# A change to a kernel

A Trainium2 kernel in raw Bass. Each change is traced through the code before it is run; then its result is given, and at the end why.

## The inputs

The reference program's inputs, by name, type and shape:

~~~text
x: float32 [2, 1024, 256]
ctx_1024: float32 [2, 77, 256]
mask_Bx1xSxS2_bk1: bool [2, 1, 1024, 77]
mask_Bx1xSxS2_ik1: int32 [2, 1, 1024, 77]
mask_BxSxS2_ik1: int32 [2, 1024, 77]
mask_BxS2_bf1: bool [2, 77]
L0_xattn_Wq: float32 [256, 256]
L0_xattn_bq: float32 [256]
L0_xattn_Wk: float32 [256, 256]
L0_xattn_bk: float32 [256]
L0_xattn_Wv: float32 [256, 256]
L0_xattn_bv: float32 [256]
L0_xattn_Wo: float32 [256, 256]
L0_xattn_bo: float32 [256]
L0_ffn_gate_w: float32 [8, 256]
L0_ffn_gate_b: float32 [8]
L0_ffn_expert_w: float32 [8, 256, 256]
L0_ffn_expert_b: float32 [8, 256]
L1_xattn_wq: float32 [256, 256]
L1_xattn_wk: float32 [256, 256]
L1_xattn_wv: float32 [256, 256]
L1_xattn_wo: float32 [256, 256]
L1_xattn_bo: float32 [256]
L1_ffn_rhs: float32 [256, 256]
L2_xattn_gamma: float32 [256]
L2_xattn_beta: float32 [256]
L2_ffn_gate_weight: float32 [8, 256]
L2_ffn_e_score_correction_bias: float32 [8]
L2_ffn_gate_proj: float32 [8, 128, 256]
L2_ffn_up_proj: float32 [8, 128, 256]
L2_ffn_down_proj: float32 [8, 256, 128]
L3_xattn_Wq: float32 [256, 1024]
L3_xattn_Wk: float32 [256, 256]
L3_xattn_Wv: float32 [256, 256]
L3_xattn_Wo: float32 [1024, 256]
L3_xattn_rel_pos_bias: float32 [16, 768]
L3_ffn_router_w: float32 [256, 8]
L3_ffn_router_b: float32 [8]
L3_ffn_w1: float32 [8, 256, 1024]
L3_ffn_b1: float32 [8, 1024]
L3_ffn_w2: float32 [8, 1024, 256]
L3_ffn_b2: float32 [8, 256]
L3_ffn_ow1: float32 [256, 1024]
L3_ffn_ob1: float32 [1024]
L3_ffn_ow2: float32 [1024, 256]
L3_ffn_ob2: float32 [256]
~~~

## The kernel

This version passes the check below. Parts that the changes do not touch are left out, as marked.

~~~python
import numpy as np
import concourse.bass as bass
from concourse import mybir
from contextlib import ExitStack
F32 = mybir.dt.float32
F32R = mybir.dt.float32r
BF16 = mybir.dt.bfloat16
I32 = mybir.dt.int32
U8 = mybir.dt.uint8
ALU = mybir.AluOpType
ACT = mybir.ActivationFunctionType
AX = mybir.AxisListType
# ... lines 13 to 15 left out
D = 256
CL = 77
HC = 8 * CL
QC = 4 * CL
NEG = -float(2 ** 50)
MAGIC = 12582912.0
NJ = 23
# ... lines 23 to 43 left out
class Lane:
# ... lines 45 to 47 left out
    def wait(self, *toks):
        for k in toks:
            if k is None:
                continue
            if isinstance(k, list):
                self.wait(*k)
                continue
            self.box.held.setdefault(self, []).append(k)
    def put(self, cost, fn, counter=None, late=0.0):
        tok = Token() if counter is not None else None
        self.box.ops.append((self, self.box.held.pop(self, []), cost, fn, counter, tok, late))
        return tok
# ... lines 60 to 66 left out
    def commit(self, op):
        _, waits, cost, fn, counter, tok, late = op
        start = self.t
        for k in waits:
            start = max(start, k.t)
            if self.seen.get(k.sem, 0) < k.v:
                self.seen[k.sem] = k.v
                self.prog.append((0, k.sem, k.v))
        self.t = start + cost
        if counter is None:
            self.prog.append((1, fn, None, 0))
        else:
            tok.sem, tok.v, inc = counter()
            tok.t = self.t + late
            self.prog.append((1, fn, tok.sem, inc))
# ... lines 82 to 89 left out
class Ring:
    def __init__(self, n):
        self.q = [(i, []) for i in range(n)]
    def get(self):
        while not self.q:
            yield
        return self.q.pop(0)
    def free(self, i, *toks):
        self.q.append((i, list(toks)))
    def after(self, *toks):
        self.q = [(i, t + list(toks)) for i, t in self.q]
def bc(ap, dims):
    return bass.AP(tensor=ap.tensor, offset=ap.offset, ap=[list(ap.ap[0])] + [list(d) for d in dims])
def build_model(nc, I, out, last=8):
    ctx = ExitStack()
    with ctx:
# ... lines 106 to 110 left out
        PE, AC, DV, PO, SP = (Lane(sem(n), box) for n in ("pe", "act", "dve", "pool", "sp"))
        ps = ctx.enter_context(nc.psum_tensor("ps", [P, 8, 512], F32))
# ... lines 113 to 143 left out
        SLOT = sb("SLOT", [P, 2, 2, 8], I32)
        EIDF = sb("EIDF", [P, 2, 24])
        EID = sb("EID", [P, 2, 24], I32)
        CNT3 = sb("CNT3", [1, 12], I32)
        ST = sb("ST", [P, 4, 24])
        SM = sb("SM", [P, 4, 32])
        SMI = sb("SMI", [P, 4, 4], I32)
# ... lines 151 to 171 left out
        xs_d = [nc.dram_tensor(f"xs{b}", [NJ * P, D], F32, kind="Internal").ap() for b in range(2)]
        ys_d = [nc.dram_tensor(f"ys{b}", [NJ * P, D], F32, kind="Internal").ap() for b in range(2)]
# ... lines 174 to 177 left out
        T = {}
        counts = {}
        dsem = {}
        def arrives(key):
            if key not in dsem:
                dsem[key] = sem("d_" + key)
            def counter():
                counts[key] = counts.get(key, 0) + 16
                return dsem[key], counts[key], 16
            return counter
        def dma(lane, key, o, i, cost=650.0, late=2000.0, **kw):
            n = 1
# ... lines 190 to 195 stand in the diff
                yield
            return T[key]
        tok = None
        for g in range(4):
            T["x", 0, g] = dma(SP, f"x{g}", X[:, 4 * g:4 * g + 4, :], I["x"][4 * g:4 * g + 4].rearrange("t p d -> p t d"))
            if g == 0:
                dma(SP, "cst", CST[:, :], I["cst"])
                dma(SP, "cst", IDN[:, :], I["idn"])
# ... lines 204 to 229 left out
        MKI = YB[0:CL, :, :].rearrange("p s d -> p (s d)").bitcast(I32)[:, 0:512]
# ... lines 231 to 234 left out
        dma(SP, "cst2", UB_F := XS[:, 0, 0:128], I["umat"])
        dma(SP, "cst2", ROPE[:, :, :, :], I["rope"])
        dma(SP, "cst2", GB[:, 0:8], I["gb0"].partition_broadcast(P))
        dma(SP, "cst2", GB[:, 8:16], I["cb2"].partition_broadcast(P))
        dma(SP, "cst2", GB[:, 16:24], I["rb3"].partition_broadcast(P))
        dma(SP, "cst2", GBET[:, 0, :], I["gamma"].partition_broadcast(P))
        dma(SP, "cst2", GBET[:, 1, :], I["beta"].partition_broadcast(P))
        for k, n in enumerate(("gw0", "gw2", "rw3")):
            dma(SP, "cst2", GW[:, k], I[n].rearrange("(k p) e -> p k e", p=P))
        dma(SP, "cst2", B1[:, :, :], I["b1"])
        dma(SP, "cst2", CN[0:CL, 0, 0:D], I["ctx"][0])
        T["cst2"] = dma(SP, "cst2", CN[0:CL, 1, 0:D], I["ctx"][1])
# ... lines 247 to 264 left out
        def act(o, i, fn, n, **kw):
            return AC.do(60 + n / 1.2, lambda e: e.activation(o, i, fn, **kw))
        def tt(o, a, b_, op, n):
            return DV.do(65 + n / 0.96, lambda e: e.tensor_tensor(o, a, b_, op=op))
        def ts(o, a, s1, s2, op0, op1, n):
            return DV.do(65 + n / 0.96, lambda e: e.tensor_scalar(o, a, s1, s2, op0=op0, op1=op1)) if op1 is not None else \
                DV.do(65 + n / 0.96, lambda e: e.tensor_scalar(o, a, s1, None, op0=op0))
        def stt(o, a, s, b_, op0, op1, n):
            return DV.do(65 + n / 0.96, lambda e: e.scalar_tensor_tensor(o, a, s, b_, op0=op0, op1=op1))
# ... lines 274 to 279 left out
        def pts(o, a, s1, s2, op0, op1, n):
            return PO.do(200 + n / 1.2, lambda e: e.tensor_scalar(o, a, s1, s2, op0=op0, op1=op1))
        def ptt(o, a, b_, op, n):
            return PO.do(150 + 2.5 * n / 1.2, lambda e: e.tensor_tensor(o, a, b_, op=op))
        def consts():
# ... lines 285 to 287 left out
            for k, (d, n) in enumerate(((xs_d[0], NJ * 2 * P), (xs_d[1], NJ * 2 * P), (xs3_d, NS3 * 2))):
# ... lines 289 to 311 left out
            T["mk", 0] = ts(MK[:, 0, :], MKU, NEG, None, ALU.mult, None, 2048)
# ... lines 313 to 317 left out
            DV.wait(T["cst2"])
            T["cst2b"] = vcopy(UB[:, :], UB_F, P)
            rXS.after(T["cst2b"])
            T["cts"] = ts(CTS[:, :, :, :], CT[:, :, :, :], 1.0 / 16, None, ALU.mult, None, 308)
            yield
        def ln4(src, toks, dst, wfree):
            s, fr = yield from rST.get()
            DV.wait(fr, toks)
            sm = SM[:, s]
            for i in range(4):
                a = DV.do(335, lambda e, i=i: e.bn_stats(ST[:, s, 6 * i:6 * i + 6], src[:, i, :]))
            yield
            DV.wait(a)
            for i in range(4):
                a = DV.do(75, lambda e, i=i: e.bn_aggr(sm[:, 2 * i:2 * i + 2], ST[:, s, 6 * i:6 * i + 6]))
            yield
# ... lines 334 to 364 stand in the diff
        xfree = {}
        def xn_chunk(b, c, layer):
            t0 = 8 * b + 4 * c
            toks = []
            if layer == 0:
                toks.append((yield from need("x", 0, 2 * b + c)))
            else:
                for t in range(t0, t0 + 4):
                    toks.append((yield from need("x", layer, t)))
            k = yield from ln4(X[:, t0:t0 + 4, :], toks, XN[:, t0:t0 + 4, :], xfree.get((b, c), []))
            T["xn", layer, b, c] = k
            return k
        def xn_turn(b, c, k):
            t0 = 8 * b + 4 * c
            s, fr = yield from rXNT.get()
            done, pt = [], []
            for i in range(2):
                g, gf = yield from gen.get()
                PE.wait(gf, k)
                for j in range(2):
                    for h in range(2):
                        p = tr(bank(g, 128, off=128 * (2 * j + h)), XN[:, t0 + 2 * i + j, 128 * h:128 * h + 128], mark=(j + h == 2))
                AC.wait(fr, p)
                o = XNT[:, s, :, 256 * i:256 * i + 256].rearrange("p h (j n) -> p j h n", j=2)
                done.append(act(o, bank(g).rearrange("p (j h n) -> p j h n", j=2, h=2), ACT.Copy, 512))
                gen.free(g, done[-1])
                pt.append(p)
# ... lines 392 to 394 left out
        def kv01(l, b):
            yield from need("sel")
            w = WA[l]
            for h in range(2):
# ... lines 399 to 404 left out
                if l == 0:
                    a = ts(kt, bank(g, CL), KB[:, h:h + 1], None, ALU.add, None, CL)
# ... lines 407 to 420 left out
            AC.wait(p, T.get(("va", b)), T["sel"])
# ... lines 422 to 441 left out
        def lnq01(l, b, c):
            k = yield from xn_chunk(b, c, 2 * l)
            s, done, pt = yield from xn_turn(b, c, k)
            xfree[b, c] = pt
            q, fr = yield from rQT.get()
            w = WA[l]
            a = []
            for h in range(2):
                g, gf = yield from gen.get()
                PE.wait(gf, done, (yield from need(f"w{l}", 2)))
                for k in range(2):
                    p = mm(bank(g), w[:, 2, k, 128 * h:128 * h + 128], XNT[:, s, k, :], k == 0, k == 1, 512, mark=k == 1)
                AC.wait(p, fr)
                if l == 0:
                    AC.wait(T["vec"])
                    a.append(act(QT[:, q, h, :], bank(g), ACT.Identity, 512, bias=QB[:, h:h + 1]))
                else:
                    a.append(act(QT[:, q, h, :], bank(g), ACT.Copy, 512))
                gen.free(g, a[-1])
                yield
            rXNT.free(s, p)
            T["q", l, b, c] = (q, a)
            T["quse", l, b, c] = []
        def softmax(sl, mask):
            m, fr = yield from rMX.get()
            src = ps[:, 2 * sl:2 * sl + 2, 0:QC].rearrange("p j (h c) -> p j h c", c=CL)
            DV.wait(mask, fr)
            a = red(MX[:, m, :].rearrange("p (j h) -> p j h", j=2), src, ALU.max, HC)
# ... lines 470 to 472 left out
            a = tt(PB[:, e, 0:HC].rearrange("p (j h c) -> p j h c", j=2, c=CL), src, bc(MX[:, m, 0:1], [[4, 2], [1, 4], [0, CL]]), ALU.subtract, HC)
# ... lines 474 to 476 left out
            AC.wait(a)
# ... lines 478 to 480 left out
        def turn(e, tok):
            u, uf = yield from rPT.get()
            g, gf = yield from gen.get()
            PE.wait(gf, tok)
            for j in range(4):
                p = tr(bank(g, 128, off=128 * j), PB[:, e, 128 * j:128 * j + 128], mark=j == 3)
            AC.wait(uf, p)
            a1 = act(PT[:, u, 0:512], bank(g), ACT.Copy, 512)
            gen.free(g, a1)
            yield
            g, gf = yield from gen.get()
            PE.wait(gf)
            p = tr(bank(g, 128), PB[:, e, 512:640], mark=True)
            rPB.free(e, p)
            DV.wait(uf, p)
            a2 = vcopy(PT[:, u, 512:640], bank(g, 128), 128)
# ... lines 497 to 504 stand in the diff
            mk = yield from need("mk", l)
            if h == 0:
                o, of = yield from rATT.get()
                T["att", l, t] = o
            else:
                o, of = (yield from need("att", l, t)), []
            sl, sf = yield from sco.get()
            PE.wait(sf, T["sel"], mk, qa, kx)
            for j in range(2):
                mm(ps[:, 2 * sl + j, 0:QC], MK[:, l, 128 * t:128 * t + 128], SELB[:, :], True, False, QC, "b")
                p = mm(ps[:, 2 * sl + j, 0:QC], QT[64 * j:64 * j + 64, q, h, 128 * i:128 * i + 128], KX[l][64 * j:64 * j + 64, b, h, :], False, True, QC, mark=j == 1)
            T["quse", l, b, c].append(p)
            if len(T["quse", l, b, c]) == 8:
                rQT.free(q, *T["quse", l, b, c])
            yield
            e, tok = yield from softmax(sl, p)
            u, toks = yield from turn(e, tok)
            vx = yield from need("vx", l, b, h)
            g, gf = yield from gen.get()
            PE.wait(gf, toks, vx, T["cst2b"])
            mm(bank(g, 136), OB[96:97, :], ZROW, True, False, 136, "b")
            for j in range(5):
                n = 17 * BLKN[j]
                p = mm(bank(g, n, off=17 * BLK0[j]), PT[:, u, 128 * j:128 * j + 128], VX[l][:, b, h, j, 0:n], False, j == 4, n, mark=j == 4)
            rPT.free(u, p)
            yield
            r, rf = yield from rREC.get()
            o17 = bank(g, 136).rearrange("p (h d) -> p h d", h=8)
            DV.wait(p, rf)
            a = recip(REC[:, r, :], bc(bank(g, 1, off=16), [[17, 8]]), 8)
            DV.wait(a, of)
            a = tt(ATT[:, o, 128 * h:128 * h + 128].rearrange("p (h d) -> p h d", h=8), o17[:, :, 0:16], bc(REC[:, r, 0:1], [[1, 8], [0, 16]]), ALU.mult, 128)
            rREC.free(r, a)
            gen.free(g, a)
            T["atth", l, t, h] = a
            yield
        def tail01(l, t):
            a0 = yield from need("atth", l, t, 0)
            a1 = yield from need("atth", l, t, 1)
            o = T["att", l, t]
            u, uf = yield from rOT.get()
            g, gf = yield from gen.get()
            PE.wait(gf, a0, a1)
            tr(bank(g, 128), ATT[:, o, 0:128])
            p = tr(bank(g, 128, off=128), ATT[:, o, 128:256], mark=True)
            rATT.free(o, p)
            AC.wait(p, uf)
            a = act(OT[:, u, :, :].rearrange("p k n -> p (k n)"), bank(g, 256), ACT.Copy, 256)
            gen.free(g, a)
            yield
            g, gf = yield from gen.get()
            w = WA[l]
            PE.wait(gf, a, (yield from need(f"w{l}", 3)), T["br", 0])
            for k in range(2):
                mm(bank(g, D), OT[:, u, k, :], w[:, 3, k, :], k == 0, False, D)
            p = mm(bank(g, D), ONES[:, :], BR[:, 2304 + 256 * l:2560 + 256 * l], False, True, D, "r", mark=True)
            rOT.free(u, p)
            T["w1use" if l else "w0use", t] = p
            yield
            DV.wait(p)
            a = tt(X[:, t, :], X[:, t, :], bank(g, D), ALU.add, D)
            gen.free(g, a)
            T["x", 2 * l + 1, t] = a
            yield
        def first_max(v, oh, tmp, m, n, idx, tok, g=8):
            DV.wait(tok)
# ... lines 571 to 586 left out
        def RV_SCR(m, g):
            return bass.AP(tensor=m.tensor, offset=m.offset + 8, ap=[list(m.ap[0]), [1, g]])
        def r8(b, k):
            return RT[:, b, k, :].rearrange("p (t e) -> p t e", e=8)
        def logits(b, layer, wi, bias):
            outs = []
            for c in range(2):
                k = yield from xn_chunk(b, c, layer)
                s, done, pt = yield from xn_turn(b, c, k)
                g, gf = yield from gen.get()
                PE.wait(gf, done, T["cst2"])
# ... lines 598 to 602 left out
                DV.wait(p, T.get(("lgfree", b)), T["cst2"])
                o = LG[:, b, 4 * c:4 * c + 4, :]
                src = bank(g, 32).rearrange("p (t e) -> p t e", e=8)
                if bias is None:
                    a = vcopy(o, src, 32)
                else:
                    a = tt(o, src, bc(GB[:, bias:bias + 1], [[0, 4], [1, 8]]), ALU.add, 32)
                gen.free(g, a)
                outs.append(a)
                yield
            return outs
        def dispatch(b, layer, oh1, oh2, tok):
            DV.wait(tok, T.get(("mbfree", b)))
# ... lines 616 to 643 left out
            a = stt(pos, bc(first, [[0, 8], [1, 8]]), 128.0, bank(g, 64).rearrange("p (t e) -> p t e", e=8), ALU.mult, ALU.add, 64)
# ... lines 645 to 659 left out
            a = tt(t3, bc(end[0:1, :], [[0, NJ], [1, 8]]), cst(C_END, [[8, NJ], [1, 8]], 1), ALU.is_le, NJ * 8)
            DV.wait(a)
            yield
            a = red(EIDF[0:1, b, 0:NJ], t3, ALU.add, NJ * 8)
            DV.wait(a, T.get(("eidfree", b)))
            yield
            T["eid", layer, b] = ts(EID[0:1, b, 0:NJ], EIDF[0:1, b, 0:NJ], 7.0, None, ALU.min, None, NJ)
            yield
            PO.wait(sl, T["zero", b], T.get(("xsfree", b)), T["xn", layer, b, 0], T["xn", layer, b, 1])
# ... lines 669 to 673 left out
            T["xs", layer, b] = sc
            for c in range(2):
                xfree[b, c] = xfree[b, c] + [sc]
        def XST_E(b):
            return RT[0:1, b, 2:5, :].rearrange("p k n -> p (k n)")[:, 0:8 * NJ].rearrange("p (j e) -> p j e", e=8)
        def scatter(b, dst, src, idx):
            return PO.put(1040, lambda e: e.indirect_dma_start(out=dst[:, :], out_offset=bass.IndirectOffsetOnAxis(ap=idx, axis=0), in_=src, in_offset=None), arrives(f"sc{b}"), 2400)
        def gather(key, src, dst, idx):
            return PO.put(1040, lambda e: e.indirect_dma_start(out=dst, out_offset=None, in_=src[:, :], in_offset=bass.IndirectOffsetOnAxis(ap=idx, axis=0)), arrives(key), 2400)
        def route0(b):
            lg = yield from logits(b, 1, 0, 0)
            l8 = LG[:, b]
            rv = lambda k: RV[:, b, k, :]
            a = yield from first_max(l8, r8(b, 0), r8(b, 8), rv(0), 8, C_IDX, lg)
            DV.wait(a)
            a = stt(r8(b, 2), r8(b, 0), -1e30, l8, ALU.mult, ALU.add, 64)
            yield
            a = yield from first_max(r8(b, 2), r8(b, 1), r8(b, 8), rv(2), 8, C_IDX, a)
            T["lgfree", b] = a
            d = tt(rv(4), rv(2), rv(0), ALU.subtract, 8)
            AC.wait(d)
            e = act(rv(5), rv(4), ACT.Exp, 8)
            yield
            DV.wait(e)
            s = ts(rv(4), rv(5), 1.0, None, ALU.add, None, 8)
            DV.wait(s)
            s = recip(rv(6), rv(4), 8)
            DV.wait(s)
            s = tt(rv(7), rv(5), rv(6), ALU.mult, 8)
            T["gate", 1, b] = s
            yield from dispatch(b, 1, 0, 1, a)
        def route2(b):
# ... lines 706 to 708 left out
            AC.wait(lg)
            a = act(r8(b, 0), l8, ACT.Exp, 64, scale=-1.0)
# ... lines 711 to 713 left out
            a = ts(RT[:, b, 1, :], RT[:, b, 0, :], 1.0, None, ALU.add, None, 64)
# ... lines 715 to 727 left out
            a = stt(tm, o1, -1e30, g4, ALU.mult, ALU.add, 32)
# ... lines 729 to 741 left out
            a = stt(r8(b, 3), r8(b, 0), -1e30, r8(b, 7), ALU.mult, ALU.add, 64)
# ... lines 743 to 752 left out
            w = stt(rv(0), rv(4), 1e-20, rv(5), ALU.add, ALU.add, 8)
# ... lines 754 to 756 left out
            DV.wait(w)
            tt(rv(6), rv(4), rv(1), ALU.mult, 8)
            T["gate", 5, b] = tt(rv(7), rv(5), rv(1), ALU.mult, 8)
            yield from dispatch(b, 5, 0, 1, T["gate", 5, b])
        regs = {}
        def expert(layer, b, j):
            xs = yield from need("xs", layer, b)
            eid = yield from need("eid", layer, b)
# ... lines 765 to 773 stand in the diff
            PE.wait(gf, d)
            tr(bank(g, 128), XS[:, s, 0:128])
            p = tr(bank(g, 128, off=128), XS[:, s, 128:256], mark=True)
            rXS.free(s, p)
            AC.wait(p, uf)
            a = act(XST[:, u, :, :].rearrange("p k n -> p (k n)"), bank(g, 256), ACT.Copy, 256)
            gen.free(g, a)
            yield
            y, yf = yield from rYB.get()
            if layer == 5:
                hb, hf = yield from rHB.get()
                ht, tf = yield from rHT.get()
            g, gf = yield from gen.get()
            if layer == 1:
                PE.wait(gf, a, eid, (yield from need("ew")), (yield from need("br", 1)))
                PE.quiet(600, lambda e: load_eid(e, b, j))
                for k in range(2):
# ... lines 791 to 799 stand in the diff
                PE.quiet(600, lambda e: load_eid(e, b, j))
                for k in range(2):
                    f = lambda e, k=k, o=bank(g, D): e.matmul(o, XST[:, u, k, :], EWF[:, bass.ds(regs["v"] * 256 + 2048 * k, 256)], start=k == 0, stop=k == 1)
                    if k == 0:
                        PE.quiet(427, f)
                p = PE.do(427, f, late=230)
                rXST.free(u, p)
                yield
                AC.wait(p, hf)
                a = act(HB[:, hb, 0, :], bank(g, 128), ACT.Tanh, 128, scale=0.5)
                yield
                DV.wait(a)
                a = stt(HB[:, hb, 0, :], HB[:, hb, 0, :], 1.0, bank(g, 128), ALU.add, ALU.mult, 128)
                DV.wait(a)
                yield
                a = stt(HB[:, hb, 1, :], HB[:, hb, 0, :], 0.5, bank(g, 128, off=128), ALU.mult, ALU.mult, 128)
# ... lines 816 to 819 left out
                p = tr(bank(g, 128), HB[:, hb, 1, :], mark=True)
                rHB.free(hb, p)
                AC.wait(p, tf)
                a = act(HT[:, ht, :], bank(g, 128), ACT.Copy, 128)
                gen.free(g, a)
                yield
                g, gf = yield from gen.get()
                PE.wait(gf, a)
# ... lines 828 to 836 stand in the diff
                a = act(YB[:, y, :], bank(g, D), ACT.Copy, D)
            else:
                DV.wait(p, yf)
                a = vcopy(YB[:, y, :], bank(g, D), D)
            gen.free(g, a)
            yield
            SP.wait(a, T.get(("ysfree", b)))
            d = dma(SP, f"yst{y}", ys_d[b][128 * j:128 * j + 128, :], YB[:, y, :])
            rYB.free(y, d)
            T.setdefault(("ys", layer, b), []).append(d)
# ... lines 847 to 854 left out
        def combine(layer, b, t):
            gt = yield from need("gate", layer, b)
            ys = yield from need("ys", layer, b)
            while len(ys) < NJ:
                yield
            gs = []
            s, sf = yield from rGA.get()
            PO.wait(sf, ys)
            for k in range(2):
                gs.append((2 * s + k, gather(f"ga{s}{k}", ys_d[b], GA[:, 2 * s + k, :], SLOT[:, b, k, t:t + 1])))
            T.setdefault(("gdone", layer, b), []).extend([d for _, d in gs])
            if len(T["gdone", layer, b]) == 16:
                T["ysfree", b] = T["gdone", layer, b]
                T["slotfree", b] = T["gdone", layer, b]
            yield
            for k in range(2):
                q, d = gs[k]
                DV.wait(d, gt)
                a = stt(X[:, 8 * b + t, :], GA[:, q, :], RV[:, b, 6 + k, t:t + 1], X[:, 8 * b + t, :], ALU.mult, ALU.add, D)
                DV.wait(a)
                yield
            rGA.free(s, a)
            T["x", layer + 1, 8 * b + t] = a
        rGA = Ring(2)
        def rhs_quant():
# ... lines 880 to 885 left out
            a = ts(sc, am, 1e-12, float(np.float32(1.0) / np.float32(127.0)), ALU.max, ALU.mult, 2)
# ... lines 887 to 890 left out
            for h in range(2):
                a = ts(raw[:, h, :], raw[:, h, :], rs[:, h:h + 1], 127.0, ALU.mult, ALU.min, 256)
            DV.wait(a)
            a = ts(raw, raw, -127.0, MAGIC, ALU.max, ALU.add, 512)
            DV.wait(a)
            a = ts(raw, raw, -MAGIC, None, ALU.add, None, 512)
            yield
            for k in range(2):
                g, gf = yield from gen.get()
                PE.wait(gf, a, T["cst"])
                for h in range(2):
                    p = tr(bank(g, 128, off=128 * h), raw[:, h, 128 * k:128 * k + 128], mark=h == 1)
                AC.wait(p)
# ... lines 904 to 912 stand in the diff
            PE.wait(gf, a, b_)
            for h in range(2):
                p = mm(bank(g, 128, off=128 * h), onf, raw[:, h, 0:128], True, True, 128, mark=h == 1)
            AC.wait(p)
            T["rhs"] = [act(RSC[:, :], bank(g, 256), ACT.Copy, 256), c]
            gen.free(g, T["rhs"][0])
            T["rawfree"] = p
            yield
# ... lines 921 to 923 left out
        def quant(b, c):
            k = yield from xn_chunk(b, c, 3)
            t0 = 8 * b + 4 * c
            s = c
            am, sc, rs = (LSC2[:, b, c, 4 * j:4 * j + 4] for j in range(3))
            xq = XN[:, t0:t0 + 4, :]
# ... lines 930 to 933 left out
            a = ts(sc, am, 1e-12, float(np.float32(1.0) / np.float32(127.0)), ALU.max, ALU.mult, 4)
# ... lines 935 to 939 left out
            for i in range(4):
                a = ts(xq[:, i, :], xq[:, i, :], rs[:, i:i + 1], 127.0, ALU.mult, ALU.min, 256)
# ... lines 942 to 944 left out
            a = ts(xf, xf, -127.0, MAGIC, ALU.max, ALU.add, 1024)
            DV.wait(a)
            yield
            a = ts(xf, xf, -MAGIC, None, ALU.add, None, 1024)
# ... lines 949 to 951 left out
            for i in range(4):
# ... lines 953 to 957 left out
                pts_.append(p)
                AC.wait(p, uf)
# ... lines 960 to 968 left out
                y, yf = yield from rYB.get()
                DV.wait(p, yf, rq)
                v = stt(YB[:, y, :], bank(g, D), sc[:, i:i + 1], RSC[:, :], ALU.mult, ALU.mult, D)
                gen.free(g, v)
                DV.wait(v)
                yield
                v = tt(X[:, t0 + i, :], X[:, t0 + i, :], YB[:, y, :], ALU.add, D)
                rYB.free(y, v)
# ... lines 977 to 984 stand in the diff
            s, done, pt = yield from xn_turn(b, c, k)
            t0 = 8 * b + 4 * c
            mk = yield from need("mk", 2)
            m, mf = yield from rMX.get()
            e, ef = yield from rPB.get()
            g, gf = yield from gen.get()
            PE.wait(gf, done, mk, T["sel"], T["cts"])
            for i in range(4):
                mm(bank(g, CL, off=CL * i), MK[:, 0, 128 * (t0 + i):128 * (t0 + i) + 128], SELB[:, 0:CL], True, False, CL, "b")
# ... lines 994 to 1000 left out
            AC.wait(a, ef)
            for i in range(4):
                x = act(PB[:, e, CL * i:CL * i + CL], bank(g, CL, off=CL * i), ACT.Exp, CL, bias=MX[:, m, i:i + 1])
# ... lines 1004 to 1012 left out
            AC.wait(p, uf)
# ... lines 1014 to 1016 left out
            O = XN[:, t0:t0 + 4, :]
            r, rf = yield from rREC.get()
            for i in range(4):
                g, gf = yield from gen.get()
                PE.wait(gf, a, T["sel"], T["cst2"])
                p = mm(bank(g, D + 1), PT[0:CL, u, 128 * i:128 * i + 128], CN[0:CL, b, :], True, True, D + 1, mark=True)
                DV.wait(p, rf, pt)
                v = recip(REC[:, r, i:i + 1], bank(g, 1, off=D), 1)
                DV.wait(v)
                v = ts(O[:, i, :], bank(g, D), REC[:, r, i:i + 1], None, ALU.mult, None, D)
                gen.free(g, v)
                yield
            rPT.free(u, p)
            rREC.free(r, v)
            for i in range(4):
                PO.wait(T["x", 4, t0 + i], T["cst2"])
                z = ptt(X[:, t0 + i, :], X[:, t0 + i, :], GBET[:, 1, :], ALU.add, 256)
            k = yield from ln4(O, [v], O, [])
            yield
            for i in range(4):
                DV.wait(k, z)
                v = tt(O[:, i, :], O[:, i, :], GBET[:, 0, :], ALU.mult, D)
                DV.wait(v)
                yield
                v = tt(X[:, t0 + i, :], X[:, t0 + i, :], O[:, i, :], ALU.add, D)
                T["x", 5, t0 + i] = v
                yield
            xfree[b, c] = [v]
# ... lines 1045 to 1049 left out
        def prep3():
            used = []
            for t in range(NT):
                used.append((yield from need("w1use", t)))
# ... lines 1054 to 1068 left out
            a = ts(MF3, m3, 0.0, NEG, ALU.is_equal, ALU.mult, 154)
            DV.wait(a)
            T["mrow"] = vcopy(MROW[:, :, :].rearrange("p b (h c) -> p b h c", c=CL), bass.AP(tensor=MF3.tensor, offset=MF3.offset, ap=[list(MF3.ap[0]), [CL, 2], [0, 4], [1, CL]]), 2 * QC)
            yield
            for b in range(2):
# ... lines 1074 to 1080 left out
                src = bank(g, D, CL).rearrange("p (h d) -> p h d", d=64)
                k4 = kr.rearrange("p (h d) -> p h d", d=64)
                t4 = t2.rearrange("p (h d) -> p h d", d=64)
                tt(k4, src, bc(ROPE[0:CL, 0, 0, 0:1], [[0, 4], [1, 64]]), ALU.mult, 256)
                tt(t4[:, :, 0:32], src[:, :, 32:64], bc(ROPE[0:CL, 0, 1, 0:1], [[0, 4], [1, 32]]), ALU.mult, 128)
                a = tt(t4[:, :, 32:64], src[:, :, 0:32], bc(ROPE[0:CL, 0, 1, 32:33], [[0, 4], [1, 32]]), ALU.mult, 128)
# ... lines 1087 to 1099 left out
                AC.wait(p, z1)
                yield
                v = bank(g, QC).rearrange("p (h c) -> p h c", c=CL)
                act(KBD[0:64, b, :, 0:CL], v[0:64], ACT.Copy, QC, scale=0.125)
                a = act(KBD[64:128, b, :, CL:2 * CL], v[64:128], ACT.Copy, QC, scale=0.125)
# ... lines 1105 to 1126 left out
                for h in range(2):
                    for j in range(5):
# ... lines 1129 to 1133 left out
                        AC.wait(p, used)
# ... lines 1135 to 1142 left out
            rT1.after(p, a)
        MK3 = sb("MK3", [97, 160], U8)[96:97, 0:154]
        MF3 = KT[96:97, :, :].rearrange("p b c -> p (b c)")
        def ln3(b, c):
            k = yield from xn_chunk(b, c, 6)
            s, done, pt = yield from xn_turn(b, c, k)
            xfree[b, c] = pt
            T["q3", b, c] = (s, done)
# ... lines 1151 to 1156 stand in the diff
                rb, rf = yield from rRB.get()
                SP.wait(rf, T["prep3"])
                T["rb", t] = (rb, dma(SP, f"rb{rb}", RB[:, rb, :], I["relb"][t % 8]))
            rb, rbt = yield from need("rb", t)
            u, uf = yield from rT1.get()
            w, wf = yield from rQRT.get()
            g, gf = yield from gen.get()
            PE.wait(gf, done, T["wq3"])
            for k in range(2):
                p = mm(bank(g), XNT[:, s, k, 128 * i:128 * i + 128], WQ3[:, k, 512 * h:512 * h + 512], k == 0, k == 1, 512, mark=k == 1)
            T["q3use", b, c].append(p)
# ... lines 1168 to 1172 left out
            src = bank(g).rearrange("p (h d) -> p h d", d=64)
            DV.wait(p, uf)
            tt(t1, src, bc(ROPE[:, t % 8, 0, 0:1], [[0, 8], [1, 64]]), ALU.mult, 512)
            tt(t2[:, :, 0:32], src[:, :, 32:64], bc(ROPE[:, t % 8, 1, 0:1], [[0, 8], [1, 32]]), ALU.mult, 256)
            a = tt(t2[:, :, 32:64], src[:, :, 0:32], bc(ROPE[:, t % 8, 1, 32:33], [[0, 8], [1, 32]]), ALU.mult, 256)
            gen.free(g, a)
            yield
            PO.wait(a)
            a = ptt(QT[:, u, 0, :], QT[:, u, 0, :], QT[:, u, 1, :], ALU.add, 512)
# ... lines 1182 to 1187 left out
            AC.wait(p, wf)
# ... lines 1189 to 1208 left out
            T.setdefault(("rbuse", t), []).append(a)
# ... lines 1210 to 1215 left out
            AC.wait(a, rf)
            for k in range(8):
                a = AC.do(290, lambda e_, o=p8[:, k, :], m=MX[:, m, k:k + 1], s_=REC[:, r, k:k + 1]: e_.activation(o, o, ACT.Exp, bias=m, accum_out=s_))
# ... lines 1219 to 1245 left out
        def route3(b):
# ... lines 1247 to 1281 left out
            ts(rv(3), rv(0), float(CAP), None, ALU.is_ge, None, 8)
            m = ts(MB[:, b, 72:80], rv(0), float(CAP), None, ALU.is_ge, None, 8)
# ... lines 1284 to 1295 left out
            else:
                DV.wait((yield from need("tot2")))
                T["cnt3"] = ts(CNT3[0:1, 8:9], bank(g, 1, 1, off=8), RV[0:1, 0, 21, 0:1], None, ALU.add, None, 1)
                a = ts(rv(4), bank(g, 8), RV[:, 0, 21, 0:1], None, ALU.add, None, 8)
# ... lines 1300 to 1302 left out
            a = stt(rv(5), rv(4), float(8 * CAP), rv(2), ALU.add, ALU.subtract, 8)
# ... lines 1304 to 1310 left out
            PO.wait(sl, T["zero", 2], T["xn", 7, b, 0], T["xn", 7, b, 1])
# ... lines 1312 to 1314 left out
            T["xs3", b] = sc
            T["mbfree", b] = p
        XS3 = QT[:, :, :, :].rearrange("p a b n -> p (a b n)").rearrange("p (s d) -> p s d", d=D)
        XT3 = XNT[:, :, :, :].rearrange("p a b n -> p (a b n)").rearrange("p (s k n) -> p s k n", k=2, n=P)
        HT3 = [r[:, 1024 * k:1024 * k + 1024].rearrange("p (m n) -> p m n", m=8) for r in (R3, R4) for k in range(2)]
        FW = [R2[:, 0:4096], R1[:, 0:4096], R1[:, 4096:8192], XN[:, :, :].rearrange("p t d -> p (t d)")]
        rXS3, rXT3, rHT3, wide = Ring(6), Ring(6), Ring(4), Ring(4)
        chunks3 = []
# ... lines 1323 to 1329 stand in the diff
                for b in range(2):
                    fr.append((yield from need("guuse", b)))
            elif e == 8:
                fr = [(yield from need("xs3", 0)), (yield from need("xs3", 1))]
            elif e < 3:
                fr = []
                for t in range(NT):
                    for h in range(2):
                        fr.append((yield from need("vwouse", t, h)))
            else:
                fr = yield from need("done3", e - 3)
# ... lines 1341 to 1349 left out
        def counts3():
# ... lines 1351 to 1355 left out
            for b in range(2):
                DV.wait((yield from need("rsquse", b)))
# ... lines 1358 to 1377 left out
        def ffn3(x, c, r0, n):
# ... lines 1379 to 1391 left out
            AC.wait(p, uf)
# ... lines 1393 to 1398 left out
            for q in range(2):
# ... lines 1400 to 1402 left out
                for m in range(4):
                    o, i, bias = HT3[v][:, 4 * q + m, 0:n], ps[:, g, 128 * m:128 * m + n], B1[:, x, 4 * q + m:4 * q + m + 1]
                    if q == 0:
                        AC.wait(p, vf)
                        a = act(o, i, ACT.Relu, 180, bias=bias)
                    else:
                        DV.wait(p, vf)
                        a = ts(o, i, bias, 0.0, ALU.add, ALU.max, n)
                wide.free(g, a)
                ht.append(a)
                yield
            rXT3.free(u, p)
            g, gf = yield from gen.get()
            PE.wait(gf, ht)
            fns = [lambda e, m=m, g=g: e.matmul(bank(g, D, n), HT3[v][:, m, 0:n], w2[:, m, :], start=m == 0, stop=False) for m in range(8)]
# ... lines 1418 to 1426 stand in the diff
            a = vcopy(YB[0:n, y, :], bank(g, D, n), D)
            gen.free(g, a)
            yield
            SP.wait(a)
            d = dma(SP, f"yst{y}", ys3_d[r0:r0 + n, :], YB[0:n, y, :])
            rYB.free(y, d)
            T.setdefault("ys3", []).append(d)
            yield
        NY3 = len(chunks3)
        def final3(t):
# ... lines 1437 to 1440 left out
            PO.wait(sf, ys)
# ... lines 1442 to 1453 left out
        def loads():
# ... lines 1455 to 1458 left out
            mi = XN[0:CL, 8:16, :].rearrange("p t d -> p (t d)").bitcast(I32)
# ... lines 1460 to 1470 left out
            mi = R4[0:CL, 0:2048].bitcast(I32)
# ... lines 1472 to 1474 left out
            T["mk", 1] = ts(MK[:, 1, :], mi, 0.0, NEG, ALU.is_equal, ALU.mult, 2048)
# ... lines 1476 to 1480 left out
        def loads2():
# ... lines 1482 to 1487 left out
            mi = R3[0:CL, 0:2048].bitcast(I32)
# ... lines 1489 to 1492 left out
            T["mk", 2] = ts(MK[:, 0, :], mi, 0.0, NEG, ALU.is_equal, ALU.mult, 2048)
            yield
        def loads3():
            use = []
            for b in range(2):
                use.append((yield from need("ewuse", b)))
# ... lines 1499 to 1509 left out
            T["br", 3] = tt(BR[32:33, 0:2304], raw, BR[0:1, 0:2304].bitcast(F32), ALU.subtract, 2304)
            yield
        def prep3_after():
            yield from need("br", 3)
            yield from need("rhs")
            SP.wait((yield from need("mk", 2)))
            DV.wait(T["br", 3])
            yield from prep3()
# ... lines 1518 to 1553 stand in the diff
            if last >= 5:
                out_.append(loads2())
            if last >= 6:
                out_.append(loads3())
            if last >= 7:
                out_.append(prep3_after())
            if last >= 8:
                out_ += [weights3(e) for e in (0, 1, 2, 8, 3, 4, 5, 6, 7)]
            return out_
        def ends():
            out_ = []
            if last >= 8:
                out_ += [counts3()] + [ffn3(*c) for c in chunks3]
                out_ += [final3(t) for t in range(NT)]
            return out_ + [store(t) for t in range(NT)]
        def take(ops):
            for op in ops:
                op[0].commit(op)
        def begin(op):
            t = op[0].t
            for k in op[1]:
                if k.v is None:
                    return None
                t = max(t, k.t)
            return t
# ... lines 1579 to 1590 stand in the diff
            for a in list(active):
                if a[3]:
                    continue
                box.ops, box.held = [], a[4]
                try:
                    next(a[2])
                except StopIteration:
                    active.remove(a)
                    moved = True
                a[3], a[4] = box.ops, box.held
                if a[3] and a not in active:
                    active.append(a)
                    a[2] = iter(())
            best = None
            for a in active:
# ... lines 1606 to 1616 left out
            elif not moved:
                raise RuntimeError("no task can go on: " + str(active))
        for k, v in counts.items():
            if k == "out" or k[0:2] in ("ys", "sc", "z0", "z1", "z2"):
                SP.prog.append((0, dsem[k], v))
        with nc.Block() as block:
# ... lines 1623 to 1626 left out
            def _(e):
                PO.play(e)
            @block.scalar
            def _(e):
                AC.play(e)
# ... lines 1632 to 1638 left out
def _layout(A):
# ... lines 1640 to 1686 left out
    c[:, C_END:C_END + 8 * NJ] = np.repeat(np.arange(NJ), 8)
# ... lines 1688 to 1707 left out
    I = {k: nc.dram_tensor(f"in_{k}_dram", v.shape, mybir.dt.from_np(v.dtype), kind="ExternalInput").ap() for k, v in L.items()}
# ... lines 1709 to 1712 left out
~~~

## The check

Each version is built for the chip and then run in the instruction-level simulator with its race detector on. The run must end, and the outputs must be finite and agree with the reference within bounds. A version can fail by a data race, a semaphore race, a deadlock, NaN or inf, wrong values, a read of memory that it has not written, or a refusal by the build. The simulator fills memory that was never written with NaN and refuses most reads of bytes that still belong to an earlier tile. The race detector takes semaphore waits and drains, with what follows from them, as order. Queue order serves between TensorE's matmuls and transposes, except in the row-tile case below; on another engine it does not order a compute instruction's write after an earlier compute instruction's read, whatever the distance. It also counts as data races, when nothing orders them, two engines on one PSUM bank and 32-partition quadrant, reads included; two matmuls from different row tiles of one tiling mode into one bank and quadrant; and two Pool instructions in which different Q7 cores both read or both write the same 16 partitions, the cores being counted from each operand's start partition. A wait on an engine's compute instruction covers its earlier compute instructions. Most reads of SBUF or PSUM bytes last written under another tensor's name are refused, padding included.

## Change 1, to the kernel above

~~~diff
--- before.py
+++ after.py
@@ -190,6 +190,11 @@
             for st, c in o.ap:
                 n *= c
             return lane.put(cost, lambda e: e.dma_start(o, i, **kw), arrives(key), late + n * 4 / 330)
+        some = {}
+        def each(key, n, tok):
+            some.setdefault(key, []).append(tok)
+            if len(some[key]) == n:
+                T[key] = some.pop(key)
         def need(*key):
             key = key if len(key) > 1 else key[0]
             while key not in T:
@@ -334,31 +339,31 @@
             mean, var = bc(sm[:, 0:1], [[2, 4]]), bc(sm[:, 1:2], [[2, 4]])
             ve, y, a_, b_, nm, h = (sm[:, 8 + 4 * k:12 + 4 * k] for k in range(6))
             DV.wait(a)
-            v1 = ts(ve, var, 0.0, 1e-5, ALU.max, ALU.add, 4)
-            PO.wait(v1)
-            pts(nm, mean, -1.0, 0.0, ALU.mult, ALU.add, 4)
-            w = pts(h, ve, -0.5, 0.0, ALU.mult, ALU.add, 4)
-            yield
-            DV.wait(v1)
+            k = ts(ve, var, 0.0, 1e-5, ALU.max, ALU.add, 4)
+            DV.wait(k)
+            yield
+            w = ts(h, ve, -0.5, None, ALU.mult, None, 4)
             k = ts(SMI[:, s, :], ve.bitcast(I32), 1, None, ALU.logical_shift_right, None, 4)
-            yield
+            DV.wait(k, w)
+            yield
+            k = ts(y.bitcast(I32), SMI[:, s, :], -1.0, float(0x5F3759DF), ALU.mult, ALU.add, 4)
             DV.wait(k)
-            k = ts(y.bitcast(I32), SMI[:, s, :], -1.0, float(0x5F3759DF), ALU.mult, ALU.add, 4)
-            yield
-            PO.wait(k, w)
+            yield
             for _ in range(3):
-                k = ptt(a_, y, y, ALU.mult, 4)
-                PO.wait(k)
-                k = ptt(b_, a_, h, ALU.mult, 4)
-                PO.wait(k)
-                k = pts(a_, b_, 1.5, 1.0, ALU.add, ALU.mult, 4)
-                PO.wait(k)
-                k = ptt(y, y, a_, ALU.mult, 4)
-                PO.wait(k)
-                yield
-            PO.wait(wfree)
+                k = tt(a_, y, y, ALU.mult, 4)
+                DV.wait(k)
+                yield
+                k = tt(b_, a_, h, ALU.mult, 4)
+                DV.wait(k)
+                yield
+                k = stt(y, b_, 1.5, y, ALU.add, ALU.mult, 4)
+                DV.wait(k)
+                yield
+            k = stt(nm, mean, -1.0, y, ALU.mult, ALU.mult, 4)
+            AC.wait(wfree, k)
+            yield
             for i in range(4):
-                k = pts(dst[:, i, :], src[:, i, :], nm[:, i:i + 1], y[:, i:i + 1], ALU.add, ALU.mult, 660)
+                k = act(dst[:, i, :], src[:, i, :], ACT.Identity, 256, scale=y[:, i:i + 1], bias=nm[:, i:i + 1])
             rST.free(s, k)
             yield
             return k
@@ -497,8 +502,13 @@
             gen.free(g, a2)
             yield
             return u, [a1, a2]
+        LEAD = 7
         def att01(l, t, h):
             b, c, i = t // 8, t // 4 % 2, t % 4
+            if b == 1:
+                yield from need("lead", l)
+            if t == LEAD:
+                T["lead", l] = True
             yield from need("q", l, b, c)
             q, qa = T["q", l, b, c]
             kx = yield from need("kx", l, b, h)
@@ -765,9 +775,7 @@
             s, sf = yield from rXS.get()
             SP.wait(sf, xs)
             d = dma(SP, f"xl{s}", XS[:, s, :], xs_d[b][128 * j:128 * j + 128, :])
-            T["xsl", layer, b, j] = d
-            if j == NJ - 1:
-                T["xsfree", b] = [T["xsl", layer, b, k] for k in range(NJ)]
+            each(("xsfree", b), NJ, d)
             yield
             u, uf = yield from rXST.get()
             g, gf = yield from gen.get()
@@ -791,9 +799,8 @@
                     PE.quiet(427, lambda e, k=k, o=bank(g, D): e.matmul(o, XST[:, u, k, :], EWF[:, bass.ds(regs["v"] * 256 + 2048 * k, 256)], start=k == 0, stop=False))
                 p = PE.do(107, lambda e, o=bank(g, D): e.matmul(o, ONES[:, :], BR[:, bass.ds(regs["v"] * 256, 256)], start=False, stop=True), late=230)
                 rXST.free(u, p)
-                if j == NJ - 1:
-                    T["ewuse", b] = p
-                    T["eidfree", b] = p
+                each(("ewuse", b), NJ, p)
+                each(("eidfree", b), NJ, p)
                 yield
             else:
                 PE.wait(gf, a, eid, (yield from need("gu")))
@@ -828,9 +835,8 @@
                 PE.quiet(600, lambda e: load_eid(e, b, j))
                 p = PE.do(427, lambda e, o=bank(g, D): e.matmul(o, HT[:, ht, :], EWF[:, bass.ds(regs["v"] * 256 + 4096, 256)], start=True, stop=True), late=230)
                 rHT.free(ht, p)
-                if j == NJ - 1:
-                    T["guuse", b] = p
-                    T["eidfree", b] = p
+                each(("guuse", b), NJ, p)
+                each(("eidfree", b), NJ, p)
                 yield
             if j % 2:
                 AC.wait(p, yf)
@@ -904,9 +910,9 @@
                 c = act(RSQ[:, k, :], bank(g, 256), ACT.Copy, 256)
                 gen.free(g, c)
                 yield
+            DV.wait(p, a)
             for h in range(2):
                 a = ts(raw[:, h, 0:128], IDN[:, :], sc[:, h:h + 1], None, ALU.mult, None, 128)
-                DV.wait(p)
             g, gf = yield from gen.get()
             onf = raw[:, 0, 128:256]
             b_ = DV.do(100, lambda e: e.memset(onf, 1.0))
@@ -977,8 +983,7 @@
                 T["x", 4, t0 + i] = v
                 yield
             xfree[b, c] = pts_
-            if c == 1:
-                T["rsquse", b] = p
+            each(("rsquse", b), 2, p)
         LSC2 = sb("LSC2", [P, 2, 2, 12])
         def att2(b, c):
             k = yield from xn_chunk(b, c, 4)
@@ -1151,6 +1156,10 @@
             T["q3use", b, c] = []
         def att3(t, h):
             b, c, i = t // 8, t // 4 % 2, t % 4
+            if b == 1:
+                yield from need("lead", 3)
+            if t == LEAD:
+                T["lead", 3] = True
             yield from need("prep3")
             s, done = yield from need("q3", b, c)
             if h == 0:
@@ -1323,7 +1332,6 @@
         for e in range(8):
             chunks3 += [(e, c, CAP * e + c, min(128, CAP - c)) for c in range(0, CAP, 128)]
             chunks3 += [(8, c, 8 * CAP + c, min(128, OVER - c)) for c in (256 * e, 256 * e + 128) if c < OVER]
-        done3 = {}
         def weights3(e):
             if e == 0:
                 fr = []
@@ -1418,9 +1426,7 @@
             fns.append(lambda e, g=g: e.matmul(bank(g, D, n), ONES[:, 0:n], BR[:, 256 * x:256 * x + 256], start=False, stop=True))
             p = when(x, c, 8 * 427 + 107, bank(g, D, n), *fns)
             rHT3.free(v, p)
-            done3.setdefault(x, []).append(p)
-            if len(done3[x]) == sum(k[0] == x for k in chunks3):
-                T["done3", x] = p
+            each(("done3", x), sum(k[0] == x for k in chunks3), p)
             yield
             y, yf = yield from rYB.get()
             DV.wait(p, yf)
@@ -1518,36 +1524,36 @@
         def stream(b):
             out_ = []
             if last >= 1:
-                out_ += [kv01(0, b)]
+                out_ += [(1, kv01(0, b))]
                 for c in range(2):
-                    out_.append(lnq01(0, b, c))
+                    out_.append((1, lnq01(0, b, c)))
                 for t in range(8 * b, 8 * b + 8):
-                    out_ += [att01(0, t, 0), att01(0, t, 1), tail01(0, t)]
+                    out_ += [(2, att01(0, t, 0)), (2, att01(0, t, 1)), (2, tail01(0, t))]
             if last >= 2:
-                out_.append(route0(b))
-                out_ += [expert(1, b, j) for j in range(NJ)]
-                out_ += [combine(1, b, t) for t in range(8)]
+                out_.append((0, route0(b)))
+                out_ += [(0, expert(1, b, j)) for j in range(NJ)]
+                out_ += [(0, combine(1, b, t)) for t in range(8)]
             if last >= 3:
-                out_.append(kv01(1, b))
+                out_.append((1, kv01(1, b)))
                 for c in range(2):
-                    out_.append(lnq01(1, b, c))
+                    out_.append((1, lnq01(1, b, c)))
                 for t in range(8 * b, 8 * b + 8):
-                    out_ += [att01(1, t, 0), att01(1, t, 1), tail01(1, t)]
+                    out_ += [(2, att01(1, t, 0)), (2, att01(1, t, 1)), (2, tail01(1, t))]
             if last >= 4:
-                out_ += [quant(b, 0), quant(b, 1)]
+                out_ += [(1, quant(b, 0)), (1, quant(b, 1))]
             if last >= 5:
-                out_ += [att2(b, 0), att2(b, 1)]
+                out_ += [(1, att2(b, 0)), (1, att2(b, 1))]
             if last >= 6:
-                out_.append(route2(b))
-                out_ += [expert(5, b, j) for j in range(NJ)]
-                out_ += [combine(5, b, t) for t in range(8)]
+                out_.append((0, route2(b)))
+                out_ += [(0, expert(5, b, j)) for j in range(NJ)]
+                out_ += [(0, combine(5, b, t)) for t in range(8)]
             if last >= 7:
                 for c in range(2):
-                    out_.append(ln3(b, c))
+                    out_.append((1, ln3(b, c)))
                     for t in range(8 * b + 4 * c, 8 * b + 4 * c + 4):
-                        out_ += [att3(t, 0), att3(t, 1)]
+                        out_ += [(2, att3(t, 0)), (2, att3(t, 1))]
             if last >= 8:
-                out_.append(route3(b))
+                out_.append((0, route3(b)))
             return out_
         def joint():
             out_ = [consts(), loads()]
@@ -1579,12 +1585,13 @@
         take(box.ops)
         streams = [(joint(), 3, 1), (stream(0), 5, 0), (stream(1), 5, 2), (ends(), 5, 3)]
         active = []
-        pend = [list(s[0]) for s in streams]
+        pend = [[x if isinstance(x, tuple) else (1, x) for x in s[0]] for s in streams]
         seq = 0
         while any(pend) or active:
             for k, (_, w, prio) in enumerate(streams):
                 while pend[k] and sum(a[1] == k for a in active) < w:
-                    active.append([(prio, seq), k, pend[k].pop(0), [], {}])
+                    cls, task = pend[k].pop(0)
+                    active.append([(cls, prio, seq), k, task, [], {}])
                     seq += 1
             active.sort(key=lambda a: a[0])
             moved = False
~~~

### Trace

**Step 1. The hunks.**
- `each(key, n, tok)`: collects tokens and sets `T[key]` to a list after n calls.
- `ln4`: the rsqrt refinement moves from Pool to Vector, and the final normalise from Pool to Scalar. It touches SM, SMI, ST, `src` (X or XN) and `dst` (XN).
- `LEAD = 7` and the `att01` gate: stream 1 waits on `T["lead", l]`.
- `expert`: `xsfree`, `ewuse`, `eidfree`, `guuse` now come from `each` with NJ = 23.
- `rhs_quant`: `DV.wait(p, a)` moves ahead of the loop that writes `raw[:, h, 0:128]`.
- `quant`: `rsquse` comes from `each` with 2.
- `att3`: the same lead gate under key 3.
- `weights3`/`ffn3`: the `done3` dict is replaced by `each`.
- `stream`, `pend`, `active`: each task gets a class ahead of its priority.

**Step 2. `each`.** With n = 23, calls 1 to 22 append, and call 23 sets T and pops the list, so layer 5 starts with an empty one. Every consumer sees a list. `wait` has `if isinstance(k, list): self.wait(*k)`, which also opens nested lists such as `fr.append((yield from need("guuse", b)))`. `done3` is counted by `sum(k[0] == x for k in chunks3)`, the previous count. The type is safe.

**Step 3. `ln4` arithmetic.** Is the new form the same function? h = -0.5·ve, a_ = y², b_ = a_·h, then `stt(y, b_, 1.5, y, ALU.add, ALU.mult, 4)` gives (1.5 - 0.5·ve·y²)·y, the Newton step. `nm` = -mean·y, and the activation gives y·x - mean·y. The Trainium skill's ScalarE page gives func(scale·in + bias), with per-partition pointers allowed for both. The value matches the old (x - mean)·y.

**Step 4. `ln4` order on Vector.** Trips 0, 1 and 2 each wait after a_, b_ and y. `held` is kept per task (`box.ops, box.held = [], a[4]`), so a `DV.wait(k)` before a `yield` is still attached to that task's next Vector instruction. `h` and the shift into SMI both read `ve` behind the wait on k, and `DV.wait(k, w)` covers both before y. The stt for `nm` follows the last `DV.wait(k)`. The skill's VectorE page warns that a same-engine read-after-write through a small statistic goes stale without a semaphore; every such link here has one.

**Step 5. Slots of SM and ST.** `rST.free(s, k)` now carries the last Scalar activation. The next holder does `DV.wait(fr, toks)` ahead of bn_stats. That activation waited on `nm`, hence on the earlier Vector work, so reuse of SM, SMI and ST is covered.

**Step 6. Writers of XN.** `AC.wait(wfree, k)` precedes the first activation, so the transposes and scatters of the earlier use are waited for. Among the readers are `xn_turn`, with `PE.wait(gf, k)`, and the scatters, with `PO.wait(sl, ..., T["xn", layer, b, 0], T["xn", layer, b, 1])`. The latter names tokens, so the move to Scalar carries over. The consumer in `quant` has its wait in lines left out.

**Step 7. Who writes X after the new Scalar read?** In `tail01`, Vector writes X after `DV.wait(p)`, and p descends from the transposes of XN, hence from k. In `combine`, the gather follows ys, which follow the scatter that waited on the xn tokens. Both are ordered.

The third writer is in `att2`:
`PO.wait(T["x", 4, t0 + i], T["cst2"])`
`z = ptt(X[:, t0 + i, :], X[:, t0 + i, :], GBET[:, 1, :], ALU.add, 256)`.
Pool writes X[:, t0+i, :] in place. The same rows were read earlier in this task by `xn_chunk(b, c, 4)`: on Vector by `e.bn_stats(ST[...], src[:, i, :])`, and now on Scalar by the four activations.

**Step 8. What orders z after those reads?** For b = 0, c = 0, t0 = 0: `T["x", 4, 0]` is the add `v` in `quant`, which produced X[0]. It comes before bn_stats, which itself waits for it. `T["cst2"]` is an early DMA. Neither follows bn_stats or the activations.

The removed block held `PO.wait(v1)`, with v1 on Vector after bn_aggr and bn_stats, and then `PO.wait(k, w)`. Those waits told Pool that the bn_stats reads had ended, and the normalise reads were on Pool itself. After the change `ln4` contains no Pool instruction and no Pool wait, and its reads sit on two other engines. The chain k → transposes → Exp → matmul → `v` runs over Tensor, Scalar and Vector. It reaches z only in issue order of the builder, because `v` is handed to `ln4(O, [v], O, [])` and not to Pool.

**Step 9. Can another Pool wait cover it by transitivity?** Pool's remaining printed waits are in dispatch (xn tokens of layers 1 and 5), `combine` (ys), `att3`, route3 and `final3`. While stream 0 is in `quant` and `att2`, the gate `yield from need("lead", l)` keeps stream 1 near its own layer-1 attention or still earlier. Its late scatters or gathers could give Pool recent knowledge of Vector or Scalar by chance, but all four chunks of both streams would need it at the right moment. For stream 0's chunks, its own route2 dispatch comes only after both `att2` tasks. Lines 994 to 1016 are left out; a Pool wait there cannot be excluded, and none is printed. For i = 1, 2, 3 the waits are again only `T["x", 4, t0 + i]`. The write of X is unordered against a Scalar read and a Vector read.

**Step 10. Later in `att2`.** The second `ln4` runs in place on O, with Vector reads before the Scalar writes through `AC.wait(wfree, k)`. `DV.wait(k, z)` then names both Scalar and Pool, so the products and the adds into X are ordered. Only the earlier side of z is open.

**Step 11. Lead gate.** Stream 0 sets `T["lead", l]` as soon as `att01(l, 7, 0)` starts, before its `need`s, so the flag needs nothing from stream 1's attention. Stream 1 may hold rQT or rXNT slots while it waits; the sizes of those rings are left out. Stream 0 runs ahead, with smaller prio within a class, so a cycle is not shown by the printed lines.

**Step 12. `rhs_quant`.** `DV.wait(p, a)` now precedes both writes of raw, where p is the last transposes' token and covers both k trips. The memset of `raw[:, 0, 128:256]` also follows it. This is tighter than before. Classes change only the choice among ready tasks, and unpacking `(cls, task)` matches the wrapped `pend`.

**Step 13. Weighing.** Values, types and slots hold. A slot deadlock in the builder stays possible but unshown. The leading fault is z in `att2`: Pool overwrites X rows with no semaphore path from the bn_stats and activation reads, since `PO.wait(v1)` went with the Pool code. The forecast is that the race detector reports X between Pool and Scalar or Vector.

Verdict before the run: it fails with a data race (chance of passing: 13 in 100).

### Result

The version failed with a data race.

~~~text
RaceCondition: Single-core race (core 0)
READ(s_X) without proper synchronization with prior op WRITE(s_X) which is Pool instruction #70, but this READ is only synchronized with Pool instructions through #4.
Prior Instruction I-1065 :  PL TensorTensor wait:S[q_d_cst2]>=208 out=[dt.float32@s_X_set:[[4096, 128], [1, 256]]] in=[dt.float32@s_X_set:[[4096, 128], [1, 256]], dt.float32@s_GBET_set+256:[[512, 128], [1, 256]]] op=AluOpType.add  update:S[q_pool]++1
Current Instruction I-4958 : DVE BNStats out=[dt.float32@s_ST_set+48:[[96, 128], [1, 6]]] in=[dt.float32@s_X_set:[[4096, 128], [1, 256]]]  update:S[q_dve]++1
~~~

## Trying a fix

Step 8 found this fault. Pool #70 is `z` on tile 0 in `att2`, writing `s_X`. The Vector BNStats into `s_ST_set+48`, ordered with Pool only through #4, is the unprotected read. `z` needs the layer-4 normalise token, which covers both readers.

~~~diff
--- before.py
+++ after.py
@@ -1035,5 +1035,5 @@
             rREC.free(r, v)
             for i in range(4):
-                PO.wait(T["x", 4, t0 + i], T["cst2"])
+                PO.wait(T["x", 4, t0 + i], T["xn", 4, b, c], T["cst2"])
                 z = ptt(X[:, t0 + i, :], X[:, t0 + i, :], GBET[:, 1, :], ALU.add, 256)
             k = yield from ln4(O, [v], O, [])
~~~

`T["xn", 4, b, c]` is the last Scalar activation of the chunk; it follows `nm`, and so every bn_stats. All four `z` writes then follow both kinds of read. The token is committed before `z`, so no cycle arises. The new task order may still hide a second race in left-out lines, but the other printed writers of X are ordered through their operands. Chance of passing: 77 in 100.

The patched version passed the check.

The pass confirms that `T["xn", 4, b, c]` supplies the missing order; the patched version was not run on a chip. The patch cures the fault: the write now follows all the reads of the old row. `T["x", 4, t0 + i]` is now redundant, since `xn_chunk` needs all four of those tokens first. No further place to mend shows in the printed lines.

## Why change 1 failed

The deciding rule is in the check's text, which takes semaphore waits and drains as order, and in the Trainium skill's overview, where engines synchronise only through semaphores: an in-place write needs a path from every earlier reader, not only from the row's producer. Before the change, `PO.wait(v1)` inside `ln4` held Pool's queue behind the statistics, and the normalise reads were Pool's own. Only the first of these is an order against the reported read: the check does not take Pool's queue as order for a write after an earlier read, and whether anything ordered the normalise reads in the old version is not shown. A chip would be harmed too: the layer norm could read X with beta already added.

The trace in hindsight. The forecast was right. Step 8 decided it: neither wait of z follows the statistics. The result also shows Pool writing before the read, so the overtaking is real.

Step 9 is false where it says the gate "keeps stream 1 near its own layer-1 attention": `T["lead", 1]` is set when `att01(1, 7, 0)` starts, before stream 0 reaches `quant`, and key 3 gates only `att3`, so no gate holds stream 1 then. The finding does not rest on it. Step 7 is also incomplete where it calls `att2` "the third writer" of X: the add in `quant`, `v = tt(X[:, t0 + i, :], X[:, t0 + i, :], YB[:, y, :], ALU.add, D)`, writes X in place as well. That add is on Vector and is not the reported pair.

Step 9's open doubt, a Pool wait in the left-out parts of lines 994 to 1016 (1001 to 1003 and 1013 are printed), is settled for the named pair: none ordered it. Step 11's ring sizes stay unprinted; the patched version keeps that gate and does not deadlock.

To carry over. When work moves off an engine, list the waits that left with it, and for each later in-place write on that engine check that a wait or an explicit drain, its own or an earlier one on its engine, with what follows from it, still covers every earlier reader of those bytes, not just their producer.
